# A change to a kernel

A Trainium2 kernel in raw Bass. Each change is traced through the code before it is run; then its result is given, and at the end why.

## The inputs

From the reference program:

~~~python
kernel_name = 'mk_recurrent_d2_jaxref_r8_2af2d1'
~~~

The reference program's inputs, by name, type and shape:

~~~text
L0_attn_x: float32 [8, 512, 128]
L0_attn_Wq: float32 [128, 128]
L0_attn_bq: float32 [128]
L0_attn_Wk: float32 [128, 128]
L0_attn_bk: float32 [128]
L0_attn_Wv: float32 [128, 128]
L0_attn_bv: float32 [128]
L0_attn_Wp: float32 [128, 128]
L0_attn_bp: float32 [128]
L0_ffn_gate_w: float32 [128, 8]
L0_ffn_w_gate: float32 [8, 128, 256]
L0_ffn_w_up: float32 [8, 128, 256]
L0_ffn_w_down: float32 [8, 256, 128]
L0_ffn_ws_gate: float32 [128, 256]
L0_ffn_ws_up: float32 [128, 256]
L0_ffn_ws_down: float32 [256, 128]
L1_attn_Wq: float32 [256, 128]
L1_attn_Wk: float32 [256, 128]
L1_attn_Wv: float32 [128, 128]
L1_attn_Wo: float32 [128, 128]
L1_ffn_cn_w1: float32 [128, 128]
L1_ffn_cn_b1: float32 [128]
L1_ffn_cn_w2: float32 [128, 64]
L1_ffn_cn_b2: float32 [64]
L1_ffn_cn_w3: float32 [64, 32]
L1_ffn_cn_b3: float32 [32]
L1_ffn_cn_w4: float32 [32, 1]
L1_ffn_cn_b4: float32 [1]
L1_ffn_gc_w1: float32 [128, 64]
L1_ffn_gc_b1: float32 [64]
L1_ffn_gc_w2: float32 [64, 32]
L1_ffn_gc_b2: float32 [32]
L1_ffn_gc_w3: float32 [32, 1]
L1_ffn_gc_b3: float32 [1]
L1_ffn_adaptive_range: float32 [1]
~~~

## The kernel

This version passes the check below. Parts that the changes do not touch are left out, as marked.

~~~python
from contextlib import ExitStack
import numpy as np
import concourse.bass as bass
from concourse import mybir
F32 = mybir.dt.float32
BF16 = mybir.dt.bfloat16
F32R = mybir.dt.float32r
U32 = mybir.dt.uint32
I32 = mybir.dt.int32
ALU = mybir.AluOpType
ACT = mybir.ActivationFunctionType
AX_X = mybir.AxisListType.X
P = 128
C = 128
B, T = 8, 512
# ... lines 16 to 44 left out
def wait(engine, semaphore, count):
    if isinstance(count, int) and count <= 0:
        return
    engine.wait_ge(semaphore, count)
# ... lines 49 to 84 left out
        S = {}
# ... lines 86 to 140 left out
def scale_rows(dve, S, c):
    for t in range(TT * c, TT * (c + 1)):
        last = dve.tensor_scalar(S["s"][:, t, :], S["x"][:, t, :], S["mean_var"][:, t, 0:1], S["rstd"][:, t:t + 1], ALU.subtract, ALU.mult)
# ... lines 144 to 152 left out
def attention0(nc, io, S):
    scale = DH ** -0.5
    PROBS = 12
    with ExitStack() as ctx:
# ... lines 157 to 160 left out
        full = [sb(f"full{i}", [P, T]) for i in range(2)]
        parts = [sb(f"parts{i}", [P, 2, T], F32R) for i in range(2)]
# ... lines 163 to 173 left out
        yT = full[0]
# ... lines 175 to 181 left out
        before = [sb(f"before{i}", [P, HALF + NT, E]) for i in range(2)]
# ... lines 183 to 194 left out
        signed, summed, meaned, differed = sem("signed"), sem("summed"), sem("meaned"), sem("differed")
# ... lines 196 to 202 left out
        inverted, scaled, offset = sem("inverted"), sem("scaled"), sem("offset")
# ... lines 204 to 211 left out
        filled = sem("filled")
# ... lines 213 to 268 left out
        def wait_bank(engine, n):
            if n >= 3 and units[n - 3][0:2] == ("gather", B - 1):
                wait(engine, last_read, units[n - 3][2] + 1)
            else:
                wait(engine, unit_read, n - 2)
# ... lines 274 to 278 left out
        def _(sp):
            def spread(b, op):
# ... lines 281 to 285 left out
                for n, pair in enumerate(HALVES):
                    sp.dma_start(S["spread"][b % 2][op, :, n].rearrange("r m t -> m r t"), parts[op][:, pair[op], :].bitcast(F32)).then_inc(written, 16)
# ... lines 288 to 384 left out
        def _(pool):
# ... lines 386 to 414 left out
            def split_one(b, op, done):
                f, pt = full[op], parts[op]
                wait(pool, unit_read, unit_no["qk", b, op] + 1)
                if b >= 1:
                    wait(pool, written, WRITES * b)
                pool.tensor_copy(pt[:, 0, :], f[:, :]).then_inc(high, 1)
                wait(pool, high, 2 * b + op if b else 1)
                pool.tensor_tensor(pt[:, 1, :], f[:, :], pt[:, 0, :], ALU.subtract).then_inc(done, 1)
            def binarise_rest():
# ... lines 424 to 426 left out
                pool.tensor_tensor(diff[:, two, :], sign[:, two, :], w[:, two, :], ALU.subtract).then_inc(laid_out, 1)
# ... lines 428 to 435 left out
            for i in range(2):
# ... lines 437 to 441 left out
                pool.memset(va[i][:, :, 1::2, 2 * DH + 1:2 * DH + 2], 1.0).then_inc(filled, 1)
# ... lines 443 to 447 left out
            split_one(0, 0, split_q)
            split_one(1, 0, split_q)
            split_one(1, 1, split_k)
# ... lines 451 to 478 left out
            for s in range(LAST):
# ... lines 480 to 487 left out
                if s in FIRST_QK_AT:
                    split_one(LEAD - 1, FIRST_QK_AT.index(s), (split_q, split_k)[FIRST_QK_AT.index(s)])
                if t - 1 in GATHER_AT and b >= 1:
                    scale_rows(b - 1, GATHER_AT.index(t - 1))
                for op in projected_at(b, t):
                    split_one(b + LEAD, op, (split_q, split_k)[op])
# ... lines 494 to 728 left out
        def _(act):
            def read_qk(b, op):
# ... lines 731 to 736 left out
                act.activation(full[op][:, :], bank_of(n)[:, :], ACT.Identity, bias=S["bqk"][:, op:op + 1]).then_inc(unit_read, 1)
# ... lines 738 to 831 left out
            act.wait_ge(filled, 1)
# ... lines 833 to 887 left out
        def _(dve):
# ... lines 889 to 902 left out
            def scale(c):
                dve.wait_ge(inverted, c + 1)
                for t in range(TT * c, TT * (c + 1)):
                    last = dve.tensor_scalar(x[:, t, :], x[:, t, :], mean_var[:, t, 0:1], rstd[:, t:t + 1],
                                             ALU.subtract, ALU.mult)
# ... lines 908 to 912 left out
            def binarise():
                two = slice(0, 2)
                dve.wait_ge(signed, 1)
                dve.tensor_tensor(diff[:, two, :], sign[:, two, :], w[:, two, :], ALU.subtract).then_inc(differed, 1)
                dve.wait_ge(summed, 1)
                dve.tensor_scalar(alpha[:, 4:6], alpha[:, two], 1.0 / C, None, ALU.mult).then_inc(meaned, 1)
                dve.wait_ge(differed, 1)
# ... lines 920 to 944 left out
            dve.tensor_copy(parts[1][:, 0, :], full[1][:, :]).then_inc(first_high, 1)
            dve.wait_ge(first_high, 1)
            dve.tensor_tensor(parts[1][:, 1, :], full[1][:, :], parts[1][:, 0, :], ALU.subtract).then_inc(split_k, 1)
# ... lines 948 to 959 left out
            dve.wait_ge(filled, 2)
# ... lines 961 to 996 left out
            def choose(n):
# ... lines 998 to 1000 left out
                elif n == 3:
                    dve.wait_ge(route_step, 1)
                    dve.tensor_tensor(shifted[:, :, :], prob[:, :, :], over(top), ALU.subtract).then_inc(route_step, 1)
# ... lines 1004 to 1116 left out
def moe(nc, io, S):
# ... lines 1118 to 1121 left out
    with ExitStack() as ctx:
# ... lines 1123 to 1159 left out
        EARLY = slice(0, TT * (B - 3))
# ... lines 1161 to 1269 left out
        def _(act):
# ... lines 1271 to 1293 left out
            act.activation(S["root"][:, EARLY], S["vare"][:, EARLY], ACT.Sqrt).then_inc(S["rooted"], 1)
# ... lines 1295 to 1299 left out
        def _(dve):
# ... lines 1301 to 1336 left out
            for n in range(ALL):
# ... lines 1338 to 1342 left out
                elif v in ADD_AT:
# ... lines 1344 to 1350 left out
                    if c == B - 2:
                        dve.wait_ge(measured, 2 * (B - 3))
                        dve.tensor_scalar(S["vare"][:, EARLY], S["mean_var"][:, EARLY, 1], EPS_LN, None, ALU.add).then_inc(S["rooted"], 1)
                    if 1 <= c < B - 1:
                        finish(c - 1)
                elif v == 2 * B - 2:
                    dve.wait_ge(S["rooted"], ROOTED)
                    dve.reciprocal(S["rstd"][:, EARLY], S["root"][:, EARLY]).then_inc(S["rooted"], 1)
                    finish(B - 2)
            finish(B - 1)
def second_layer(nc, io, S):
    CYCLES = 3
    D2, D3 = C // 2, C // 4
    GROUP = 4
    SLOTS = CYCLES * B // GROUP
    ALL = SLOTS * GROUP
    with ExitStack() as ctx:
# ... lines 1368 to 1371 left out
        full = [sb(f"full{i}", [P, T]) for i in range(2)]
        rest = sb("rest", [P, T])
        parts = [sb(f"parts{i}", [P, 3, T], BF16) for i in range(4)]
# ... lines 1375 to 1406 left out
        zeroed, filled = sem("zeroed"), sem("filled")
        qk_mm, qk_read, qk_cast = sem("qk_mm"), sem("qk_read"), sem("qk_cast")
        differed, split = sem("differed"), sem("split")
# ... lines 1410 to 1420 left out
        scaled, turned, stored = S["scaled"], S["turned"], S["stored"]
# ... lines 1422 to 1433 left out
        EARLY = ((0, 1), (2,), (3,), (), (4, 5), (6,), (7,))
# ... lines 1435 to 1444 left out
        def wait_now(engine, n):
            if n < B:
                wait(engine, stored, n + 1)
            else:
                wait(engine, updated[n % 2], (n - B) // 2 + 1)
        ROUNDS = 10
        QK_AT, CAST_AT, GATHER_AT, TURN_AT, PROJECT_AT, VALUES_AT = (1, 4, 7, 9), (2, 5, 8, 9), (2, 3), 5, 6, 8
        def qk_at(n):
            return (3,) + QK_AT[1:] if n == 0 else QK_AT
        def cast_at(n):
            return (4,) + CAST_AT[1:] if n == 0 else CAST_AT
        def pieces(u):
            g, r = 2 * (u // 5), u % 5
            if r < 2:
                return ((g + r, 0, 0),)
            if r < 4:
                return ((g + r - 2, 3, 0), (g + r - 2, 1, P))
            return ((g, 2, 0), (g + 1, 2, 2 * P))
        def columns(piece):
            g, kt, at = piece
            return slice(at, at + T - kt * P)
        def by_pairs(a):
            return a.rearrange("p t (c two j) s -> p (t c) two j s", two=2, j=GH)
        def by_strips(a):
            return a.rearrange("p (c s) -> p c s", s=STRIP)[:, :, 0:2 * (DH + 1)]
        @block.sync
        def _(sp):
            def stage(b, par, half, op):
                done = stack_b if half else stack_a
                wait(sp, done, STACK * (b - 1))
                wait(sp, split, 4 * b + 2 * half + op + 1)
                sp.dma_start(S["staged"][par][half, op].rearrange("s d h t -> (d h) s t"), parts[2 * half + op][:, :, :]).then_inc(staged, 16)
            def stack(b, par, half, ops=range(2)):
                done = stack_b if half else stack_a
                wait(sp, staged, 32 * (2 * b + half + 1))
                wait(sp, s_mm, 4 * ROUNDS * (b - 2) + 2 * ROUNDS * (half + 1))
                heads = slice(8 * half, 8 * half + 8)
                for op in ops:
                    for first, end in RUNS[op]:
                        part = PAIRS[first][op]
                        src = S["staged"][par][half, op, part:part + end - first].rearrange("s d h t -> (s d) h t")
                        sp.dma_start((qs, ks)[op][par][DQ1 * first:DQ1 * end, heads, :], src).then_inc(done, 16)
            def store(b):
                wait(sp, so_out, 16 * b)
                wait(sp, so_done, b + 1)
                sp.dma_start(io["out"][b].rearrange("(t p) c -> p t c", p=P), so[:, :, :]).then_inc(so_out, 16)
            def swap(n):
                t = n % B
                wait_now(sp, n)
                if n < B:
                    wait(sp, turned, n + 1)
                sp.dma_start(swapped[0:D2, t, :], now(n)[D2:C, :]).then_inc(swap_in[t], 16)
                sp.dma_start(swapped[D2:C, t, :], now(n)[0:D2, :]).then_inc(swap_in[t], 16)
            for n in range(ALL):
                if n == B:
                    stage(0, 0, 0, 0)
                    stage(0, 0, 0, 1)
                swap(n)
                if n in (B + 1, B + 2):
                    stack(0, 0, 0, (n - B - 1,))
                if n in (B + 5, B + 6):
                    stage(0, 0, 1, n - B - 5)
                if n in (B + 8, B + 9):
                    stack(0, 0, 1, (n - B - 8,))
            for half in range(2):
                stage(1, 1, half, 0)
                stage(1, 1, half, 1)
                stack(1, 1, half)
            for i in range(B):
                for half in range(2):
                    if i + 2 < B:
                        stage(i + 2, i % 2, half, 0)
                        stage(i + 2, i % 2, half, 1)
                    if i >= 1 and half == 0:
                        store(i - 1)
                    if i + 2 < B:
                        stack(i + 2, i % 2, half)
            for pair in range(2):
                wait(sp, so_out, 16 * (B - 1 + pair))
                wait(sp, so_done, B + pair)
# ... lines 1525 to 1540 stand in the diff
                wait(pool, c_mm, 2 * (b - 1))
                for t in range(3):
                    two = by_pairs(va[par])[:, 2 * t:2 * t + 2, :, :, :].rearrange("p c two j s -> p c two (j s)")
                    pool.tensor_tensor(earlier[par][:, t, :].rearrange("p (c n) -> p c n", c=2), two[:, :, 0, :], two[:, :, 1, :], ALU.add).then_inc(summed, 1)
                for t in range(1, 3):
                    wait(pool, summed, 5 * b + 2 + t)
                    pool.tensor_tensor(earlier[par][:, t, :], earlier[par][:, t, :], earlier[par][:, t - 1, :], ALU.add).then_inc(summed, 1)
            def lay_values():
                for i in range(2):
                    pool.memset(va[i][:, :, :, :].bitcast(U32), 0).then_inc(zeroed, 1)
                pool.wait_ge(zeroed, 2)
                for i in range(2):
# ... lines 1553 to 1572 stand in the diff
        def _(pe):
            def q_k(b, par, k):
                half, op = k // 2, k % 2
                w = S["wk1T"] if op else S["wq1T"]
                wait(pe, qk_read, 4 * b + k)
                to = S["misc"] if b < 2 else misc2
                pe.matmul(to[:, :], w[:, half * P:(half + 1) * P], S["xnT"][:, T * b:T * (b + 1)], start=True, stop=True).then_inc(qk_mm, 1)
            def values(b, par):
                for t in range(TT):
                    last = pe.matmul(misc[:, t * P:(t + 1) * P], S["xnT"][:, T * b + t * P:T * b + (t + 1) * P], S["wv1T"],
                                     start=True, stop=True)
                last.then_inc(v_mm, 1)
            def score(b, par, u, j):
                n = 4 * u + j
                if u == 0 and j == 0:
                    wait(pe, stack_a, STACK * (b + 1))
                if u == ROUNDS // 2 and j == 0:
                    wait(pe, stack_b, STACK * (b + 1))
                if b == 0 and u == 0:
                    wait(pe, (lay[1], lay[3], lay[3], lay[3])[j], (ALL // 2, ALL - 1, ALL - 3, ALL - 2)[j])
                wait(pe, squared, 4 * ROUNDS * b + n - 3)
                for piece in pieces(u):
                    g, kt, at = piece
                    last = pe.matmul(quad[:, n % 4, columns(piece)], ks[par][:, GH * g + j, kt * P:(kt + 1) * P],
                                     qs[par][:, GH * g + j, kt * P:T], start=True, stop=True)
                last.then_inc(s_mm, 1)
            def weigh(b, par, u):
                wait(pe, masked, ROUNDS * b + u + 1)
                if u % 5 == 0:
                    wait(pe, o_read, 2 * b + u // 5)
                if u == 0:
                    wait(pe, v_read, 2 * b + 2)
                for piece in pieces(u):
                    g, kt, at = piece
                    for j in range(GH):
                        last = pe.matmul(av[STRIP * j:STRIP * (j + 1), kt * P:T], va[par][:, kt, GH * g + j, :],
                                         probs[:, (4 * ROUNDS * b + 4 * u + j) % 12, columns(piece)], start=(u % 5 == 0),
                                         stop=(u % 5 == 4 and piece == pieces(u)[-1]), skip_group_check=True)
                last.then_inc(av_mm, 1)
            def gather(b, par, pair):
                if b == B - 1 and pair == 1:
                    wait(pe, o_read, 2 * B + 1)
                if pair == 0:
                    wait(pe, v_read, 2 * min(b + 2, B))
                    wait(pe, o_read, 2 * b + 2)
                    wait(pe, summed, 5 * b + 5)
                else:
                    wait(pe, gate_read, B)
                    wait(pe, prod_done, b)
                for k in range(2):
                    t = 2 * pair + k
                    for half in range(2):
                        at = k * WIDE + half * P
                        last = pe.matmul(gather_bank[pair][:, at:at + P], osb[par][:, half, t * P:(t + 1) * P], S["ident"], is_transpose=True,
                                         start=(k == 0 and half == 0), stop=True, skip_group_check=True)
                    if t >= 1:
                        last = pe.matmul(by_strips(gather_bank[pair][:, k * WIDE:(k + 1) * WIDE]), S["ones"], by_strips(earlier[par][:, t - 1, :]),
                                         start=False, stop=True, skip_group_check=True)
                last.then_inc(c_mm, 1)
            def turn_y(b):
                wait(pe, yn_done, 2 * b + 2)
                for t in range(TT):
                    last = pe.transpose(misc[:, t * P:(t + 1) * P], yn[:, t, :], S["ident"])
                last.then_inc(yt_mm, 1)
            def project(b):
                wait(pe, yt_read, b + 1)
                for t in range(TT):
                    last = pe.matmul(S["misc"][:, t * P:(t + 1) * P], yT[:, t * P:(t + 1) * P], S["wo1T"],
                                     start=True, stop=True)
                last.then_inc(pr_mm, 1)
            def turn_gate(t):
                pe.wait_ge(gated, t + 1)
                wait(pe, gate_read, t)
                wait(pe, qk_read, 8)
                for m in range(TT):
                    last = pe.transpose(S["misc"][:, m * P:(m + 1) * P], gate[t % 2][:, m * P:(m + 1) * P], S["ident"])
                last.then_inc(gate_mm, 1)
            def main(i, par, n):
                for u in range(ROUNDS):
                    for j in range(GH):
# ... lines 1653 to 1718 left out
            for k in range(SLOTS + 1):
                n = GROUP * k
                more = k < SLOTS
# ... lines 1722 to 1729 left out
                if not more:
                    for c in EARLY[k]:
# ... lines 1732 to 1748 left out
                if more:
# ... lines 1750 to 1752 left out
                    elif k >= 2:
                        for c in EARLY[k][:-1]:
# ... lines 1755 to 1762 left out
                if more:
                    if k >= 1:
                        for c in EARLY[k][-1:]:
# ... lines 1766 to 1793 left out
        def _(act):
            def read_qk(b, k):
                half, op = k // 2, k % 2
                wait(act, qk_mm, 4 * b + k + 1)
                wait(act, split, 4 * b + k - 1)
                act.activation(full[op][:, :], (S["misc"] if b < 2 else misc2)[:, :], ACT.Copy).then_inc(qk_read, 1)
# ... lines 1800 to 1823 left out
            def main(i, par, n):
                for u in range(ROUNDS):
                    squares(i, u)
                    if n == 0 and u == 1:
                        for c in EARLY[SLOTS]:
# ... lines 1829 to 1867 left out
            for k in range(SLOTS + 1):
                n = GROUP * k
                more = k < SLOTS
                if more:
                    layer1(n)
                if k == 0:
                    store_tile(act, S, 1)
                    store_tile(act, S, 2)
                    read_qk(0, 0)
                if k == 1:
                    store_tile(act, S, 6)
                if k >= 1:
                    layer3(k - 1)
                if more:
                    layer1(n + 1)
                if k == 0:
                    store_tile(act, S, 3)
                if k == 1:
                    store_tile(act, S, 7)
                if k >= 1:
                    layer4(n - GROUP)
                    layer4(n - GROUP + 1)
                if k == 1:
                    context_net(0)
                if more:
                    layer2(2 * k)
                    if k == 1:
                        context_net(1)
                    elif k >= 2:
                        for c in EARLY[k][:-1]:
                            read_qk(c // 4, c % 4)
                    layer1(n + 2)
                    if k == 1:
                        context_net(2)
                    if k == 0:
                        store_tile(act, S, 4)
                        read_qk(0, 1)
                    layer1(n + 3)
                if k >= 1:
                    layer4(n - GROUP + 2)
                    layer4(n - GROUP + 3)
                if more:
                    layer2(2 * k + 1)
                    if k >= 1:
                        for c in EARLY[k][-1:]:
                            read_qk(c // 4, c % 4)
                if k == 0:
                    store_tile(act, S, 5)
            for i in range(B):
                main(i, i % 2, i)
            def read_last(pair):
                two = slice(2 * P * pair, 2 * P * (pair + 1))
                wait(act, av_mm, ROUNDS * B - 1 + pair)
                wait(act, c_mm, 2 * (B - 2))
                act.activation(osb[1][:, 1, two], av[:, two], ACT.Copy).then_inc(o_read, 1)
            def read_yT_last(pair):
                two = slice(2 * P * pair, 2 * P * (pair + 1))
                wait(act, yt_mm, B + pair)
                wait(act, pr_mm, B - 1)
                act.activation(yT[:, two], bank[pair][:, two], ACT.Copy).then_inc(yt_read, 1)
            read_last(0)
            read_last(1)
            read_yT_last(0)
            read_yT_last(1)
        @block.vector
        def _(dve):
            def cast(b, k):
                half, op = k // 2, k % 2
                wait(dve, qk_read, 4 * b + k + 1)
                wait(dve, staged, 32 * (2 * b + half - 1))
                dve.tensor_copy(parts[k][:, 0, :], full[op][:, :]).then_inc(qk_cast, 1)
            def mask(b, u):
                at = 4 * ((ROUNDS * b + u) % 3)
                wait(dve, squared, 4 * ROUNDS * b + 4 * u + 4)
                if u % 5 < 2:
                    blocks, triangles = probs[:, at:at + 4, 0:P], S["tri"][:, None, :].broadcast_to([P, GH, P])
                elif u % 5 < 4:
                    blocks, triangles = probs[:, at:at + 4, 0:2 * P], S["two_tri"][:, None, :].broadcast_to([P, GH, 2 * P])
                else:
                    blocks = probs[:, at:at + 4, :].rearrange("p j (m q) -> p (j m) q", q=P)[:, 0::2, :]
                    triangles = S["tri"][:, None, :].broadcast_to([P, 2 * GH, P])
# ... lines 1949 to 1954 stand in the diff
                dve.tensor_copy(by_pairs(va[par])[:, :, 0, :, 0:DH], got[:, :, 0, :, :]).then_inc(v_read, 1)
                dve.tensor_copy(by_pairs(va[par])[:, :, 1, :, DH + 1:2 * DH + 1], got[:, :, 1, :, :]).then_inc(v_read, 1)
            def divide(b, pair):
                c = 2 * b + pair + 1
                wait(dve, c_mm, c)
                m = gather_bank[pair][:, :].rearrange("p (c j s) -> p c j s", j=GH, s=STRIP)
                dve.tensor_scalar(den[:, :, :, :], m[:, :, :, DH:2 * DH + 2:DH + 1], 2 * EPS_L1, None, ALU.add).then_inc(floored, 1)
                wait(dve, floored, c)
                dve.reciprocal(rden[:, :, :, :], den[:, :, :, :]).then_inc(rec, 1)
                wait(dve, rec, c)
                if pair == 0:
                    wait(dve, so_done, b)
                rows = yn[:, 2 * pair:2 * pair + 2, :].rearrange("p k (c two j d) -> p (k c) two j d", two=2, j=GH, d=DH)
                for two in range(2):
                    last = dve.tensor_tensor(rows[:, :, two, :, :], m[:, :, :, (DH + 1) * two:(DH + 1) * two + DH],
                                             rden[:, :, :, two, None].broadcast_to([P, 2 * H // 8, GH, DH]), ALU.mult)
                last.then_inc(yn_done, 1)
            def result(b):
                wait(dve, pr_mm, b + 1)
                dve.tensor_tensor(prod[:, :, :], S["misc"][:, :].rearrange("p (t c) -> p t c", t=TT), S["s"][:, TT * b:TT * (b + 1), :], ALU.mult).then_inc(prod_done, 1)
                wait(dve, prod_done, b + 1)
                wait(dve, so_out, 16 * b)
                dve.tensor_tensor(so[:, :, :], prod[:, :, :], S["x"][:, TT * b:TT * (b + 1), :], ALU.add).then_inc(so_done, 1)
            def main(i, par, n):
                for u in range(ROUNDS):
                    if n >= 1 or u >= 1:
                        mask(i, u)
                    if n == 0 and u == 1:
                        for c in LAST:
                            cast(c // 4, c % 4)
                    if n == 0 and u >= 2:
                        read_gate(u - 2)
                    if n <= 5 and u in cast_at(n):
                        cast(i + 2, cast_at(n).index(u))
                    if u in GATHER_AT and n >= 1:
                        divide(i - 1, GATHER_AT.index(u))
                    if u == PROJECT_AT and n >= 1:
                        result(i - 1)
                    if u == VALUES_AT and n <= 6:
                        read_v_heads(i + 1, 1 - par)
            def read_gate(t):
                dve.wait_ge(gate_mm, t + 1)
                dve.tensor_copy(S["s"][:, TT * t:TT * (t + 1), :], S["misc"][:, :].rearrange("p (m c) -> p m c", m=TT)).then_inc(gate_read, 1)
            def refine():
                wait(dve, S["rooted"], VARIED)
                dve.tensor_scalar(rstd[:, LATE].bitcast(I32), S["vare"][:, LATE].bitcast(I32), -0.5, MAGIC, ALU.mult, ALU.add).then_inc(S["rooted"], 1)
                dve.tensor_scalar(S["root"][:, LATE], S["vare"][:, LATE], -0.5, None, ALU.mult).then_inc(S["rooted"], 1)
                for k in range(NEWTON):
                    at = VARIED + 2 + 3 * k
                    dve.wait_ge(S["rooted"], at)
                    dve.tensor_tensor(S["step"][:, LATE], rstd[:, LATE], rstd[:, LATE], ALU.mult).then_inc(S["rooted"], 1)
                    dve.wait_ge(S["rooted"], at + 1)
                    dve.tensor_tensor(S["step"][:, LATE], S["step"][:, LATE], S["root"][:, LATE], ALU.mult).then_inc(S["rooted"], 1)
                    dve.wait_ge(S["rooted"], at + 2)
                    dve.scalar_tensor_tensor(out=rstd[:, LATE], in0=S["step"][:, LATE], scalar=1.5, in1=rstd[:, LATE],
                                             op0=ALU.add, op1=ALU.mult).then_inc(S["rooted"], 1)
            for c in (1, 2, 3):
                scale_rows(dve, S, c)
            for t in range(LATE.start, NT):
                last = dve.bn_stats(out=S["stats"][:, t, :], in_=S["x"][:, t, :])
            last.then_inc(g_vec, 1)
            dve.wait_ge(g_vec, MEASURED)
            for t in range(LATE.start, NT):
                last = dve.bn_aggr(out=mean_var[:, t, :], in_=S["stats"][:, t, :])
            last.then_inc(g_vec, 1)
            dve.wait_ge(g_vec, JOINED)
            dve.tensor_scalar(S["vare"][:, LATE], mean_var[:, LATE, 1], EPS_LN, None, ALU.add).then_inc(S["rooted"], 1)
            scale_rows(dve, S, 4)
            refine()
# ... lines 2024 to 2031 stand in the diff
            dve.tensor_scalar(half[:, 2:3], bias[:, AR:AR + 1], 0.3, S["sign"], ALU.mult, ALU.mult)
            dve.tensor_scalar(half[:, 3:4], bias[:, AR:AR + 1], 0.7, S["sign"], ALU.mult, ALU.mult)
            dve.tensor_scalar(half[:, 4:5], S["sign"], 0.1, None, ALU.mult).then_inc(g_vec, 1)
            wait(dve, stored, B)
            dve.tensor_scalar(context[:, :], S["means"][:, :], 1.0 / T, None, ALU.mult).then_inc(g_vec, 1)
            dve.wait_ge(g_vec, HALVED)
            dve.tensor_scalar(half[:, 5:6], half[:, 2:3], half[:, 2:3], TINY * TINY, ALU.mult, ALU.is_lt).then_inc(g_vec, 1)
            dve.wait_ge(g_vec, SMALL)
            dve.tensor_scalar(half[:, 6:7], half[:, 5:6], 2 * TINY, half[:, 2:3], ALU.mult, ALU.add).then_inc(g_vec, 1)
            dve.wait_ge(g_vec, RANGE)
            dve.reciprocal(half[:, 7:8], half[:, 6:7]).then_inc(g_vec, 1)
            dve.wait_ge(g_act, 3)
            dve.tensor_scalar(base[:, :], gt[:, :], half[:, 3:4], half[:, 4:5], ALU.mult, ALU.add).then_inc(g_vec, 1)
            dve.wait_ge(g_vec, BASE)
            dve.tensor_scalar(base[:, :], base[:, :], half[:, 7:8], None, ALU.mult).then_inc(g_vec, 1)
            dve.wait_ge(g_vec, RATIO)
            def product(n):
                t = n % B
                wait(dve, lay[3], n + 1)
                dve.wait_ge(swap_in[t], 32 * (n // B + 1))
                wait(dve, updated[n % 2], n // 2)
                dve.scalar_tensor_tensor(out=delta[n % 2], in0=twist[n % GROUP], scalar=base[:, t:t + 1], in1=swapped[:, t, :],
                                         op0=ALU.add, op1=ALU.mult).then_inc(delta_done, 1)
            def update(n):
                wait(dve, delta_done, n + 1)
                t = n % B
                dve.scalar_tensor_tensor(out=out[t // GROUP][:, t % GROUP, :], in0=delta[n % 2], scalar=half[:, 6:7], in1=now(n),
                                         op0=ALU.mult, op1=ALU.add).then_inc(updated[n % 2], 1)
            for n in range(0, ALL, 2):
                if n == ALL - GROUP:
                    read_v_heads(0, 0)
                if n == ALL - 2:
                    mask(0, 0)
                product(n)
                product(n + 1)
                update(n)
                update(n + 1)
# ... lines 2069 to 2074 stand in the diff
                two, at = slice(2 * pair, 2 * pair + 2), slice(TT * (B - 1) + 2 * pair, TT * (B - 1) + 2 * pair + 2)
                wait(dve, pr_mm, B + pair)
                dve.tensor_tensor(prod[:, two, :], quad[:, pair, 0:2 * P].rearrange("p (t c) -> p t c", t=2), S["s"][:, at, :], ALU.mult)\
                   .then_inc(prod_done, 1)
                wait(dve, prod_done, B + pair)
                wait(dve, so_out, 16 * (B - 1))
                dve.tensor_tensor(so[:, two, :], prod[:, two, :], S["x"][:, at, :], ALU.add).then_inc(so_done, 1)
            divide(B - 1, 0)
            divide(B - 1, 1)
            result_last(0)
            result_last(1)
_INS = ["L0_attn_x", "L0_attn_Wq", "L0_attn_bq", "L0_attn_Wk", "L0_attn_bk", "L0_attn_Wv", "L0_attn_bv", "L0_attn_Wp",
        "L0_attn_bp", "L0_ffn_gate_w", "L0_ffn_w_gate", "L0_ffn_w_up", "L0_ffn_w_down", "L0_ffn_ws_gate",
        "L0_ffn_ws_up", "L0_ffn_ws_down", "L1_attn_Wq", "L1_attn_Wk", "L1_attn_Wv", "L1_attn_Wo", "L1_ffn_cn_w1",
        "L1_ffn_cn_b1", "L1_ffn_cn_w2", "L1_ffn_cn_b2", "L1_ffn_cn_w3", "L1_ffn_cn_b3", "L1_ffn_cn_w4",
        "L1_ffn_cn_b4", "L1_ffn_gc_w1", "L1_ffn_gc_b1", "L1_ffn_gc_w2", "L1_ffn_gc_b2", "L1_ffn_gc_w3",
        "L1_ffn_gc_b3", "L1_ffn_adaptive_range"]
def kernel(**inputs):
    import concourse.bacc as bacc
    from concourse.bass_utils import run_bass_kernel_spmd
    nc = bacc.Bacc("TRN2", target_bir_lowering=False, num_devices=1)
    arrays = {f"in_{name}": np.ascontiguousarray(inputs[name]) for name in _INS}
    arrays["in_shape_constants"] = shape_constants()
    io = {}
    for name, a in arrays.items():
        io[name[3:]] = nc.dram_tensor(name, a.shape, mybir.dt.from_np(a.dtype), kind="ExternalInput").ap()
    io["out"] = nc.dram_tensor("out_0", (B, T, C), F32, kind="ExternalOutput").ap()
    build_program(nc, io)
    r = run_bass_kernel_spmd(nc, [arrays], core_ids=[0])
    return r.results[0]["out_0"]
~~~

## The check

Each version is built for the chip and then run in the instruction-level simulator with its race detector on. The run must end, and the outputs must be finite and agree with the reference within bounds. A version can fail by a data race, a semaphore race, a deadlock, NaN or inf, wrong values, a read of memory that it has not written, or a refusal by the build. The simulator fills memory that was never written with NaN and refuses most reads of bytes that still belong to an earlier tile.

## Change 1, to the kernel above

~~~diff
--- before.py
+++ after.py
@@ -1525,16 +1525,16 @@
                 two = slice(2 * pair, 2 * pair + 2)
                 sp.dma_start(io["out"][B - 1].rearrange("(t p) c -> p t c", p=P)[:, two, :], so[:, two, :]).then_inc(so_out, 16)
             sp.wait_ge(so_out, 16 * (B + 1))
+        def split_one(engine, c):
+            f, r, pt = full[c % 2], rest, parts[c % 4]
+            wait(engine, qk_cast, c + 1)
+            wait(engine, split, c)
+            engine.tensor_tensor(r[:, :], f[:, :], pt[:, 0, :], ALU.subtract).then_inc(differed, 1)
+            engine.tensor_tensor(pt[:, 1, :], f[:, :], pt[:, 0, :], ALU.subtract).then_inc(differed, 1)
+            wait(engine, differed, 2 * c + 2)
+            engine.tensor_tensor(pt[:, 2, :], r[:, :], pt[:, 1, :], ALU.subtract).then_inc(split, 1)
         @block.gpsimd
         def _(pool):
-            def split_one(c, k):
-                f, r, pt = full[k % 2], rest, parts[k]
-                wait(pool, qk_cast, c + 1)
-                wait(pool, split, c)
-                pool.tensor_tensor(r[:, :], f[:, :], pt[:, 0, :], ALU.subtract).then_inc(differed, 1)
-                pool.tensor_tensor(pt[:, 1, :], f[:, :], pt[:, 0, :], ALU.subtract).then_inc(differed, 1)
-                wait(pool, differed, 2 * c + 2)
-                pool.tensor_tensor(pt[:, 2, :], r[:, :], pt[:, 1, :], ALU.subtract).then_inc(split, 1)
             def sum_earlier(b, par):
                 wait(pool, v_read, 2 * b + 2)
                 pool.wait_ge(gated, B)
@@ -1553,20 +1553,15 @@
                     pool.memset(by_pairs(va[i])[:, :, 0, :, DH:DH + 1], 1.0)
                     pool.memset(by_pairs(va[i])[:, :, 1, :, 2 * DH + 1:2 * DH + 2], 1.0).then_inc(filled, 1)
             pool.wait_ge(scaled, B)
-            for k in range(SLOTS + 1):
-                if k == 4:
-                    lay_values()
-                for i in range(2):
-                    for c in EARLY[k][i:i + 1] if k < SLOTS - 1 else ():
-                        split_one(c, c % 4)
+            lay_values()
             for c in LAST:
-                split_one(c, c % 4)
+                split_one(pool, c)
             for b in range(2, B):
-                split_one(4 * b, 0)
-                split_one(4 * b + 1, 1)
+                split_one(pool, 4 * b)
+                split_one(pool, 4 * b + 1)
                 sum_earlier(b - 2, b % 2)
-                split_one(4 * b + 2, 2)
-                split_one(4 * b + 3, 3)
+                split_one(pool, 4 * b + 2)
+                split_one(pool, 4 * b + 3)
             sum_earlier(B - 2, 0)
             sum_earlier(B - 1, 1)
         @block.tensor
@@ -1949,6 +1944,7 @@
                 dve.scalar_tensor_tensor(out=blocks, in0=blocks, scalar=1.0, in1=triangles, op0=ALU.add, op1=ALU.mult).then_inc(masked, 1)
             def read_v_heads(b, par):
                 wait(dve, v_mm, b + 1)
+                dve.wait_ge(filled, min(b + 1, 2))
                 wait(dve, av_mm, ROUNDS * (b - 1))
                 wait(dve, summed, 5 * (b - 1))
                 got = misc[:, :].rearrange("p (t two j d) -> p t two j d", two=2, j=GH, d=DH)
@@ -2024,8 +2020,9 @@
             dve.wait_ge(S["rooted"], VARIED + 2 + 3 * NEWTON)
             for c in range(5, B):
                 scale_rows(dve, S, c)
-            cast(0, 0)
-            cast(0, 1)
+            for c in range(2):
+                cast(0, c)
+                split_one(dve, c)
             dve.wait_ge(S["net_in"], S["net_loads"])
             dve.tensor_scalar(half[:, 0:1], bias[:, B4:B4 + 1], 0.5, None, ALU.mult)
             dve.tensor_scalar(half[:, 1:2], bias[:, G3:G3 + 1], 0.5, None, ALU.mult)
@@ -2069,6 +2066,7 @@
                 early, i = EARLY[n // GROUP + 1], n // 2 % 2
                 for c in early[i:i + 1] if n < ALL - 2 * GROUP else ():
                     cast(c // 4, c % 4)
+                    split_one(dve, c)
             for i in range(B):
                 main(i, i % 2, i)
             def result_last(pair):
~~~

### Trace

1. The diff, in order.
   - Hunk 1: `split_one` leaves the Pool block and becomes a helper taking `(engine, c)`. It touches `full[c % 2]`, `rest`, `parts[c % 4]` and the semaphores `qk_cast`, `split`, `differed`.
   - Hunk 2: Pool drops its loop over `EARLY[k]` and runs `lay_values()` directly after `scaled`. It then splits `LAST` and c = 8 onward.
   - Hunk 3: `read_v_heads` gains `dve.wait_ge(filled, min(b + 1, 2))`.
   - Hunk 4: Vector casts and splits c = 0, 1.
   - Hunk 5: Vector splits after each early cast in the update loop.

2. Is the helper the same arithmetic? Before, it used `full[k % 2]` and `parts[k]` with k = c % 4. For c = 9 that is `full[1]`, `parts[1]`, and the new indices give the same. (c % 4) % 2 equals c % 2, so nothing shifts. The names `rest`, `parts`, `split`, `differed` and `qk_cast` are all made in the enclosing function before any block. The local `half` in `cast` does not reach the helper.

3. Which c does each engine split? SLOTS = 3*8/4 = 6 and ALL = 24. Vector runs n = 0, 2, ..., 22 with `EARLY[n // GROUP + 1]`, i = n//2 % 2, for n < 16.
   - n=0: EARLY[1][0:1] is c=2. n=2: i=1, empty.
   - n=4: c=3. n=6, 8, 10: nothing.
   - n=12: EARLY[4] = (4, 5), i=0, c=4. n=14: c=5.
   - n >= 16: nothing.

   With c = 0, 1 before the loop, Vector does 0..5. The removed Pool loop had k < 5, so it also did EARLY[0..4] = 0..5. The definition of this function's `LAST` is left out. The old Pool order used it right after 5 and before `range(2, B)` starting at 8, and counts such as `split >= c` need it to cover 6 and 7. It is unchanged. No c is lost or doubled.

4. Same-engine dependencies on Vector. The Trainium skill's Vector page warns that the DRAIN does not make a read after write safe. `cast` writes `parts[k][:, 0, :]` with `.then_inc(qk_cast, 1)`, and the split first waits `qk_cast, c + 1`. Its third instruction reads `r` and `pt[:, 1, :]` after `wait(engine, differed, 2 * c + 2)`. At c=0 that is 2, at c=5 it is 12, each reached only when both subtractions of that c have completed. Overwriting `rest` at c=1 waits `split >= 1`, which follows the earlier reader. All three hazards have real waits.

5. Can two engines' increments of `differed` or `split` mix? Pool's first split is c=6: it waits `qk_cast >= 7` and `split >= 6`. Six split increments exist only after Vector finished c=5, and those follow all twelve `differed` increments. Pool then adds 13 and 14 and waits for 14. Vector makes no split after c=5. Hence every wait value has one set of increments, and `rest` passes from Vector to Pool through `split >= 6`.

6. Does ACT still overwrite `full` safely? `read_qk` waits `split, 4 * b + k - 1`.
   - c=2 waits 1, so c=0 is finished with `full[0]`.
   - c=4 waits 3 (c=2 finished), c=5 waits 4.
   - c=7 waits 6: Vector's c=5.
   - c=8 waits 7: Pool's c=6.

   The final subtraction, which raises `split`, waits on both reads of `f`, so the count covers them.

7. Writes to `parts` against staging DMAs. For c=4, `cast` waits `staged >= 32*(2+0-1) = 32`, the full count of both b=0 half=0 DMAs, before `parts[0]` is rewritten. Vector's later write of planes 1 and 2 follows the same wait in its queue. For c=6 the cast waits 64 and Pool follows through `qk_cast >= 7`. The stages wait `split >= 4b + 2*half + op + 1`, so each DMA follows plane 2 of its part.

8. Could moving the work onto Vector close a cycle? For c <= 5 every wait inside the split is on counts Vector itself raises. The waits on ACT (`qk_read`) and on SP (`staged`) sit in `cast`, at unchanged places.
   - SP at n=8 waits `split >= 1, 2`: produced before Vector's product loop.
   - SP at n=13 waits 3 (Vector n=0) and at n=14 waits 4 (Vector n=4); product(14) and product(15), which need the later swaps, come after these.
   - At Vector n=12, cast 4 needs `staged` 32, issued by SP after swap(7).
   - ACT's c=6 in slot 5 needs `split >= 5`, supplied at Vector n=12. c=7 in main needs 6, supplied at n=14.

   Pool now waits for cast 6 with only `lay_values` before it, and nothing earlier on Vector needs Pool except `filled`. The loop does not close.

9. The removed Pool order had `lay_values` at k=4, before splits 4 and 5, so downstream engines inherited its ordering through `split`. That path is gone. What orders `va` now? `lay_values` zeroes both buffers, waits `zeroed >= 2`, then sets the ones columns, with `filled` raised once per i. `read_v_heads(0, 0)`, at n = 20, waits 1: `va[0]`'s last memset, after both zero fills. Calls with b = 1..7 wait min(b+1, 2) = 2, which covers `va[1]`.

   The first ones memset has no increment of its own. Each Q7 core works through its own partitions in order, and the second memset completes only when all cores signal, so its increment covers the first. PE's `weigh` waits `v_read >= 2b + 2`, after Vector's wait, and so inherits zeros and ones. Pool's `sum_earlier` also waits `v_read`.

10. Does the wait on `filled` have a reachable value? Only two increments are printed and min caps it at 2. Pool reaches them after `scaled >= B`, whose Vector `scale_rows` calls for c = 1..7 precede the first cast; c=0 lies outside these printed Vector calls, and the wait itself is unchanged. Earlier memsets of `va` meet no printed earlier user. The allocation lines of `va` are left out, so an alias cannot be checked.

11. Legality on Vector. All operands are SBUF tensors `[P, T]` starting at partition 0. `full` and `rest` are fp32 and `parts` is bf16, 2-byte aligned. Both inputs start in one quadrant, so the skill's hang clause does not apply. Subtraction is fp32 internally, so the three-way split keeps its values. No buffer is added.

12. Weighing. No fault follows from the printed lines. The riskiest new access is Vector's write of value heads into `va[0]`, formerly ordered by Pool's split order; `dve.wait_ge(filled, min(b + 1, 2))` closes it. Next is the Vector-to-Pool handover of `rest`, closed by `wait(engine, split, c)` at c=6. The remaining doubt is the unseen allocation and `LAST`. The forecast is a pass.

Verdict before the run: it passes the check (chance of passing: 90 in 100).

### Result

The version passed the check. It also gave the right result on a Trainium2 chip.

## Why change 1 passed

A near version failed with a data race:

~~~text
RaceCondition: Single-core race (core 0)
WRITE(a1_va0) without proper synchronization with prior op WRITE(a1_va0) which is Pool instruction #255, but this WRITE is only synchronized with Pool instructions through #254.
Prior Instruction I-9627 :  PL Memset wait:S[scaled]>=8 out=[dt.uint32@a1_va0_set:[[2048, 128], [1, 2048]]] mode=Const constant=0  update:S[a1_zeroed]++1
Current Instruction I-13401 : DVE TensorCopy wait:S[a1_v_mm]>=1 out=[dt.float32@a1_va0_set:[[2048, 128], [256, 8], [32, 4], [1, 8]]] in=[dt.float32@bank0_set:[[512, 128], [64, 8], [1, 32]]]  update:S[a1_v_read]++1
~~~

From that version to this one:

~~~diff
--- before.py
+++ after.py
@@ -1945,4 +1945,5 @@
             def read_v_heads(b, par):
                 wait(dve, v_mm, b + 1)
+                dve.wait_ge(filled, min(b + 1, 2))
                 wait(dve, av_mm, ROUNDS * (b - 1))
                 wait(dve, summed, 5 * (b - 1))
~~~

The riskiest place is `va`. Pool still zeroes both buffers and sets their ones columns in `lay_values`, while Vector copies the value heads into them in `read_v_heads`. Before the change, `lay_values()` ran at k = 4, ahead of Pool's splits 4 and 5. A consumer of those `split` counts therefore also came after the fills. ACT's read of c = 6, for example, waits `split >= 5`. That chain likely reached Vector through PE's `v_mm`, but PE's call sites are left out. Now Vector raises `split` for c = 0 to 5, so those counts say nothing about Pool's memsets.

`dve.wait_ge(filled, min(b + 1, 2))` restores the order. The first increment of `filled` follows the wait `zeroed >= 2` and the ones memsets of `va[0]`; the second covers `va[1]`.

The near version lacks only this line. Its message names Pool's zero Memset of `a1_va0` (Pool instruction #255) and Vector's TensorCopy waiting `a1_v_mm >= 1`, with Pool ordered only through #254. The deciding rule comes from the code and the message: a write needs a wait chain from the other engine's earlier write.

The moved splits hold as well. Vector waits on its own `qk_cast` and `differed`, and `rest` passes to Pool at `split >= 6`.

The trace in hindsight. The forecast was right. Step 9 decided it: it saw that the ordering inherited through `split` was gone and closed `va` with the new wait on `filled`. Steps 3 to 8 recount correctly: Vector splits 0 to 5, Pool starts at c = 6 with `differed` 13 and 14, and c = 4 waits `staged` 32. Step 3 inferred the left-out `LAST` from the old order. Step 10 left a possible alias of `va` and the c = 0 scaling open, and step 8's freedom from a cycle relied partly on left-out PE lines. The pass settles these doubts for this build in the simulator, and the chip run gave the right result.

To carry over. When work that raises a semaphore moves from one engine to another, list what else the old engine did before those increments, such as memsets. Check that each consumer of that memory still has a wait chain from it, its own or inherited.
